# A change to a kernel

A Trainium2 kernel in raw Bass. Each change is traced through the code before it is run; then its result is given, and at the end why.

## The inputs

From the reference program:

~~~python
kernel_name = 'mk_seq_preln_d1_jaxref_r8_f879c2'
~~~

The reference program's inputs, by name, type and shape:

~~~text
L0_attn_x: float32 [8, 512, 128]
L0_attn_w_qkv: float32 [384, 128]
L0_attn_w_proj: float32 [128, 128]
L0_attn_q_norm_w: float32 [8]
L0_attn_k_norm_w: float32 [8]
L0_ffn_signatures_raw: float32 [64, 128]
L0_ffn_knot_values: float32 [8]
L0_ffn_temperature: float32 [1]
L0_ffn_compress_w1: float32 [128, 32]
L0_ffn_compress_b1: float32 [32]
L0_ffn_compress_w2: float32 [32, 2]
L0_ffn_compress_b2: float32 [2]
L0_ffn_spline_w1: float32 [64, 2, 16]
L0_ffn_spline_b1: float32 [64, 16]
L0_ffn_spline_w2: float32 [64, 16, 1]
L0_ffn_spline_b2: float32 [64, 1]
L0_ffn_directions: float32 [64, 128]
L0_ffn_norm_gamma: float32 [128]
L0_ffn_norm_beta: float32 [128]
L0_ffn_output_scale: float32 [1]
~~~

## The kernel

This version passes the check below. Parts that the changes do not touch are left out, as marked.

~~~python
from contextlib import ExitStack
import numpy as np
import concourse.bass as bass
from concourse import mybir
F32 = mybir.dt.float32
BF16 = mybir.dt.bfloat16
ALU = mybir.AluOpType
ACT = mybir.ActivationFunctionType
AX = mybir.AxisListType
P = 128
B, T, D = 8, 512, 128
H, HD = 16, 8
TT = T // P
NT = B * TT
NQ = H // 4
NP = 3
ROWS = 6 * HD
SROWS = ROWS + NP
Q_PARTS = (0, 0, 0, 1, 1, 2)
K_PARTS = (0, 1, 2, 0, 1, 0)
SLOTS = 5
SW = 1024
VW = 32
NTILE, TPC, NCL = 64, 8, 8
GRID, COMP, KNOTS = 16, 32, 8
NSC = NCL + NTILE + COMP
NG = TT * NCL
LINKS = 23
TABW = 4 * GRID + 1 + D
EPS_LN, EPS_RMS = 1e-5, 1e-6
SCALE = HD ** -0.5
THETA = 32.0
BIG = 3.0e38
MASKED = -1.0e30
SAFE = 70.0
G = 16
C_ID = 0
C_MASK = C_ID + P
C_COS = C_MASK + P
C_SIN = C_COS + TT * HD
C_STEP = C_SIN + TT * HD
C_J = C_STEP + KNOTS
C_PREF = C_J + KNOTS
C_EPS = C_PREF + 8
NCONST = C_EPS + 2
V_QW = 0
V_KW = V_QW + HD
V_KNOT = V_KW + HD
V_TEMP = V_KNOT + KNOTS
V_B1 = V_TEMP + 1
V_W2 = V_B1 + COMP
V_B2 = V_W2 + 2 * COMP
V_GAM = V_B2 + 2
V_BET = V_GAM + D
V_OS = V_BET + D
NVEC = V_OS + 1
# ... lines 57 to 63 left out
def build(nc, x_d, wqkv_d, wproj_d, sig_d, cw1_d, tab_d, vec_d, const_d, out_d):
    with ExitStack() as ctx:
        def sb(name, shape, dt=F32):
            return ctx.enter_context(nc.sbuf_tensor(name, shape, dt))
        def psum(name, shape):
            return ctx.enter_context(nc.psum_tensor(name, shape, F32))
        def sem(name):
            return ctx.enter_context(nc.semaphore(name))
# ... lines 72 to 76 left out
        vec = sb("vec", [P, NVEC])
# ... lines 78 to 132 left out
        comp = sb("comp", [P, 2, NT])
        mag = sb("mag", [P, NT])
        st6c = sb("st6c", [P, NT, 6])
        mvc = sb("mvc", [P, NT, 2])
        lnrc = sb("lnrc", [P, 6, NT])
# ... lines 138 to 141 left out
        scratch = nc.dram_tensor("stacks", [B, 2, H, 6, HD, T], BF16, kind="Internal").ap()
        (const_in, w_in, x0_in, x1_in, xr_in, out_done, scr_done,
         wsc_ready, rope_ready, zeros_ready,
         stat1, mv1, ln1, r01, nw1, xn_ready, t1_done, xnT_done, z_done, z_copied, sq_done,
         ss_done, lnq, rq0, nwq, rq_done, zn_done, rope_a, rope_b, qkr_done,
         kt_done, p1_done, rest_done, p2_done, parts_done,
         s_ready, exp_done, masks_ready, v_moved, v_ready, pv_done, o_copied, ot_done, rec_done, on_done,
         op_done, onT_done, pr_done, x1_done,
         stat2, mv2, ln2, r02, nw2, xf1_ready, xf_stored, xt_done, xfT_done, sc_done, sc_copied,
         beyond_ready, smax_ready, smax_read, nmax_step, nmax_ready, shift_ps, shift_ready, shift_in,
         prep_dve, tail_dve, tail_pool, ex_done, gate_step, u7_ready, line_step, line_ready, sel_ready, hot_ready, hot_done,
         hotT_ready, got_done, got_copied, hid_ready, gelu_done, prod_ready, cpre_ready, tanh_done,
         stat3, mv3, ln3, r03, nw3, yn_ready, ygb_ready, out_ready) = [sem(n) for n in (
            "const_in w_in x0_in x1_in xr_in out_done scr_done "
            "wsc_ready rope_ready zeros_ready "
            "stat1 mv1 ln1 r01 nw1 xn_ready t1_done xnT_done z_done z_copied sq_done "
            "ss_done lnq rq0 nwq rq_done zn_done rope_a rope_b qkr_done "
            "kt_done p1_done rest_done p2_done parts_done "
            "s_ready exp_done masks_ready v_moved v_ready pv_done o_copied ot_done rec_done on_done "
            "op_done onT_done pr_done x1_done "
            "stat2 mv2 ln2 r02 nw2 xf1_ready xf_stored xt_done xfT_done sc_done sc_copied "
            "beyond_ready smax_ready smax_read nmax_step nmax_ready shift_ps shift_ready shift_in "
            "prep_dve tail_dve tail_pool ex_done gate_step u7_ready line_step line_ready sel_ready hot_ready hot_done "
            "hotT_ready got_done got_copied hid_ready gelu_done prod_ready cpre_ready tanh_done "
            "stat3 mv3 ln3 r03 nw3 yn_ready ygb_ready out_ready").split()]
        stack_in = [sem(f"stack_in{j}") for j in range(NQ)]
        hidf = hid[:, :, :, :].rearrange("p b t n -> p (b t) n")
        gotf = got[:, :, :, :].rearrange("p b t n -> p (b t) n")
        prod0 = zn[:, :, :].rearrange("p t (a n) -> p (t a) n", n=COMP)
        prod1 = qkr[:, :, :, :].rearrange("p t k (a n) -> p (t k a) n", n=COMP)
        m01 = rest[:, :, :].rearrange("p a (t n) -> p a t n", n=GRID)
        xsf = xs[:, :, :, :].rearrange("p b t d -> p (b t) d")
        xff = xf[:, :, :, :].rearrange("p b t d -> p (b t) d")
# ... lines 175 to 180 left out
        eps_ln = const[:, C_EPS:C_EPS + 1]
        eps_rms = const[:, C_EPS + 1:C_EPS + 2]
        block = ctx.enter_context(nc.Block())
        def over_batches(eng, body):
            for b in range(2):
                body(b)
            with eng.Fori(2, B - 3) as b:
                body(b)
            for b in range(B - 3, B + 2):
                body(b)
        def either(eng, main):
            eng.wait_ge(beyond_ready, 1)
            far = eng.value_load(beyond[0:1, 0:1], min_val=0, max_val=1)
            with eng.If(far > 0):
                main(True)
            with eng.Else():
                main(False)
        def place(b):
            return b if isinstance(b, int) else 2
        def later(i, n):
            return i >= n if isinstance(i, int) else True
        @block.sync
        def _(sp):
            sp.dma_start(const[:, :], const_d).then_inc(const_in, 16)
            sp.dma_start(xs[:, 0], x_d[0].rearrange("(t p) d -> p t d", p=P)).then_inc(x0_in, 16)
            sp.dma_start(vec[:, :], vec_d.broadcast_to([P, NVEC])).then_inc(w_in, 16)
            sp.dma_start(wqkv[:, :], wqkv_d).then_inc(w_in, 16)
            sp.dma_start(xs[:, 1], x_d[1].rearrange("(t p) d -> p t d", p=P)).then_inc(x1_in, 16)
            sp.dma_start(sig[:, :], sig_d).then_inc(w_in, 16)
            sp.dma_start(wproj[:, :], wproj_d).then_inc(w_in, 16)
            sp.dma_start(wsc[:, NCL + NTILE:NSC], cw1_d).then_inc(w_in, 16)
            sp.dma_start(tab[0:NTILE, :], tab_d).then_inc(w_in, 16)
            sp.dma_start(tab[NTILE:P, :], tab_d).then_inc(w_in, 16)
            for i in range(2, B):
                sp.dma_start(xs[:, i], x_d[i].rearrange("(t p) d -> p t d", p=P)).then_inc(xr_in, 16)
            def store_parts(i):
                for qk, rows in enumerate((Q_PARTS, K_PARTS)):
                    sp.wait_ge(parts_done, i * 2 + (qk + 1))
                    for r in range(6):
                        sp.dma_start(scratch[i, qk, :, r], parts[:, qk, rows[r], :]).then_inc(scr_done, 16)
            def load_stack(i, j):
                if later(i, 1):
                    sp.wait_ge(s_ready, (i - 1) * (NQ * SLOTS) + (j + 1) * SLOTS)
                for qk, st in ((0, stq), (1, stk)):
                    for hh in range(2):
                        h = 4 * j + 2 * hh
                        sp.dma_start(st[64 * hh:64 * hh + ROWS, j],
                                     scratch[i, qk, h:h + 2].rearrange("g r d t -> (r d) g t"))\
                          .then_inc(stack_in[j], 16)
            def load_stacks(i):
                sp.wait_ge(scr_done, (i + 1) * (12 * 16))
                for j in range(NQ):
                    load_stack(i, j)
            store_parts(0)
            sp.wait_ge(zeros_ready, 2)
            load_stacks(0)
            store_parts(1)
            def body(b):
                k = place(b)
                if k < B - 1:
                    load_stacks(b + 1)
                if k < B - 2:
                    store_parts(b + 2)
            over_batches(sp, body)
            for k in range(NT // G):
                sp.wait_ge(out_ready, k + 1)
                nb = G // TT
                for i in range(k * nb, (k + 1) * nb):
                    sp.dma_start(out_d[i].rearrange("(t p) d -> p t d", p=P), xs[:, i]).then_inc(out_done, 16)
            sp.wait_ge(out_done, B * 16)
        @block.tensor
        def _(pe):
            def transposes(dst, srcs):
                for t, s in enumerate(srcs):
# ... lines 255 to 270 left out
            def qk_transposed(i, qk):
                if qk == 0:
                    pe.wait_ge(qkr_done, i + 1)
                    pe.wait_ge(z_copied, (i + 1 if later(i, 1) else 2) * TT)
                    if later(i, 4):
                        pe.wait_ge(got_copied, 2 * i - 6)
                    if isinstance(i, int) and i == 1:
                        pe.wait_ge(rest_done, 2)
                else:
                    pe.wait_ge(rest_done, 2 * i + 1)
                transposes(psA, [qkr[:, t, qk, :] for t in range(TT)]).then_inc(kt_done, 1)
            def maxima(b, j):
                n = b * NQ + j
# ... lines 284 to 384 left out
            def body(b, exact):
                k = place(b)
                for s in range(NQ * SLOTS):
                    j = s // SLOTS
                    jj = (j + 1) % NQ
                    if exact and s % SLOTS == 0:
                        if j < NQ - 1 and k < B:
                            maxima(b, jj)
                        elif j == NQ - 1 and k < B - 1:
                            maxima(b + 1, jj)
                    if j < NQ - 1 and k < B:
                        scores(b, jj, s % SLOTS)
                    elif j == NQ - 1 and k < B - 1:
                        scores(b + 1, jj, s % SLOTS)
                    if s % SLOTS > 0 and k < B:
                        attend(b, j, (0, 2, 1, 3)[s % SLOTS - 1])
                    if k < B - 2:
                        if s == 1:
                            norm_transposed(b + 2)
                        if s in (3, 5, 7, 9):
                            project(b + 2, (s - 3) // 2)
                        if s == 17:
                            qk_transposed(b + 2, 0)
                        if s == 19:
                            qk_transposed(b + 2, 1)
                    if k >= 2:
                        if s == 11:
                            hot_transposed(b - 2)
                        if s in (13, 15):
                            gather(b - 2, (s - 13) // 2)
                    if 1 <= k <= B:
                        if s == 1:
                            quad_transposed(b - 1, 3, on_done, b * NQ - 1)
                        if s == 3:
                            heads_transposed(b - 1)
                        if s == 5:
                            output_projection(b - 1)
                        if s == 10:
                            router_transposed(b - 1, *((on_done, b * NQ + 1) if k < B else (x1_done, b)))
                        if s == 12:
                            router_scores(b - 1)
                    if k < B:
                        if s == 7:
                            quad_transposed(b, 0, x1_done if k >= 1 else None, b)
                        if s == 14:
                            if k >= 1:
                                quad_transposed(b, 1, sc_copied, b)
                            else:
                                quad_transposed(b, 1, on_done, 1)
                        if s == 17:
                            quad_transposed(b, 2, on_done, b * NQ + 2)
# ... lines 436 to 447 left out
            def main(exact):
                if exact:
                    maxima(0, 0)
                for s in range(SLOTS):
                    scores(0, 0, s)
                over_batches(pe, lambda b: body(b, exact))
            either(pe, main)
        @block.scalar
        def _(act):
            nc.scalar.preload_act_table_set("natural_log_exp_and_others")
            def rsqrt_start(out, tmp, in_, scale, eps, log_sem, done_sem, i):
                nc.scalar.activation(tmp, in_, ACT.Ln, bias=eps, scale=scale).then_inc(log_sem, 1)
                act.wait_ge(log_sem, i + 1)
                nc.scalar.activation(out, tmp, ACT.Exp, scale=-0.5).then_inc(done_sem, 1)
            def norm1(i):
                act.wait_ge(mv1, i + 1)
                rsqrt_start(lnr[:, 1, :], lnr[:, 0, :], mv[:, :, 1], 1.0, eps_ln, ln1, r01, i)
            def norm2(i):
                act.wait_ge(mv2, i + 1)
                rsqrt_start(lnrb[:, 1, :], lnrb[:, 0, :], mvb[:, :, 1], 1.0, eps_ln, ln2, r02, i)
            def norm_heads(i):
                act.wait_ge(ss_done, 2 * i + 2)
                rsqrt_start(rr[:, 1, :], rr[:, 5, :], rr[:, 0, :], 1.0 / HD, eps_rms, lnq, rq0, i)
            def copy_projected(i, t):
                act.wait_ge(z_done, i * TT + (t + 1))
                if t == 0 and later(i, 1):
                    act.wait_ge(zn_done, i)
                    act.wait_ge(v_moved, i)
                nc.scalar.activation(zqk[:, t, :], psA[:, 0:2 * D], ACT.Copy)
                nc.scalar.activation(vtok[:, 0, t, :], psA[:, 2 * D:3 * D], ACT.Copy).then_inc(z_copied, 1)
            def exponentials(b, j, s):
                g = b * (NQ * SLOTS) + (j * SLOTS + s)
                act.wait_ge(s_ready, g + 1)
                if s == 0 and later(b * NQ + j, 2):
                    act.wait_ge(pv_done, b * NQ + (j - 1))
                nc.scalar.activation(pt[:, j % 2, s * SW:(s + 1) * SW], psS[:, (j * SLOTS + s) % 2, :],
                                     ACT.Exp).then_inc(exp_done, 1)
            def gate_exp(i, r):
                if r == 0:
                    act.wait_ge(sc_copied, i + 1)
                    if later(i, 1):
                        act.wait_ge(u7_ready, 2 * i)
                    nc.scalar.activation(ex[:, :].rearrange("p (t c) -> p t c", c=NCL), sc[:, :, 0:NCL], ACT.Exp,
                                         scale=nrt[:, 0:1]).then_inc(ex_done, 1)
                else:
                    act.wait_ge(sel_ready, i + 1)
                    nc.scalar.activation(ex[:, :], sel[:, :], ACT.Exp, scale=nrt[:, 0:1]).then_inc(ex_done, 1)
            def copy_hot(i):
                act.wait_ge(hot_done, i + 1)
                nc.scalar.activation(hotT[:, :], psA[:, 0:2 * P], ACT.Copy).then_inc(hotT_ready, 1)
            def copy_got(i, a):
                act.wait_ge(got_done, 2 * i + (a + 1))
                src = psA[:, :].rearrange("p (t n) -> p t n", t=2)
                nc.scalar.activation(got[:, i, a:TT:2, :], src[:, :, 0:TABW], ACT.Copy).then_inc(got_copied, 1)
            def load_shift(b, j):
                n = b * NQ + j
                act.wait_ge(shift_ready, n + 1)
                for c in range(4):
                    hh, gg = c // 2, c % 2
                    act.dma_start(stq[64 * hh + ROWS:64 * hh + SROWS, j, gg, :], shift[c * NP:(c + 1) * NP, :])\
                       .then_inc(shift_in, 16)
            def body(b, exact):
                k = place(b)
                for s in range(NQ * SLOTS):
                    j = s // SLOTS
                    jj = (j + 1) % NQ
                    if exact and s % SLOTS == 0:
                        if j < NQ - 1 and k < B:
                            load_shift(b, jj)
                        elif j == NQ - 1 and k < B - 1:
                            load_shift(b + 1, jj)
                    if j < NQ - 1 and k < B:
                        exponentials(b, jj, s % SLOTS)
                    elif j == NQ - 1 and k < B - 1:
                        exponentials(b + 1, jj, s % SLOTS)
                    if k < B - 2:
                        if s in (3, 5, 7, 9):
                            copy_projected(b + 2, (s - 3) // 2)
                        if s == 11:
                            norm_heads(b + 2)
                    if k < B - 3 and s == 8:
                        norm1(b + 3)
                    if k >= 2:
                        if s == 12:
                            copy_hot(b - 2)
                        if s in (13, 15):
                            copy_got(b - 2, (s - 13) // 2)
                    if 1 <= k <= B:
                        if s == 4:
                            act.wait_ge(op_done, b)
                            nc.scalar.activation(turned[:, :], psC[:, :], ACT.Copy).then_inc(onT_done, 1)
                        if s == 7:
                            norm2(b - 1)
                        if s == 11:
                            act.wait_ge(xt_done, b)
                            nc.scalar.activation(turned[:, :], psC[:, :], ACT.Copy).then_inc(xfT_done, 1)
                        if s == 14:
                            gate_exp(b - 1, 0)
                        if s == 19:
                            gate_exp(b - 1, 1)
            act.wait_ge(const_in, 16)
            norm1(0)
            for t in range(TT):
                copy_projected(0, t)
            norm1(1)
            norm_heads(0)
            for t in range(TT):
# ... lines 555 to 557 left out
            def main(exact):
                if exact:
                    load_shift(0, 0)
                for s in range(SLOTS):
                    exponentials(0, 0, s)
                over_batches(act, lambda b: body(b, exact))
            either(act, main)
            act.wait_ge(hid_ready, B)
            nc.scalar.activation(hidf, hidf, ACT.Gelu).then_inc(gelu_done, 1)
            act.wait_ge(cpre_ready, 1)
            nc.scalar.activation(comp[:, :, :], comp[:, :, :], ACT.Tanh).then_inc(tanh_done, 1)
            for k in range(NT // G):
                act.wait_ge(mv3, k + 1)
                c = slice(k * G, (k + 1) * G)
                rsqrt_start(lnrc[:, 1, c], lnrc[:, 0, c], mvc[:, c, 1], 1.0, eps_ln, ln3, r03, k)
        @block.vector
        def _(dve):
            ncv = nc.vector
            def prepare():
                dve.wait_ge(const_in, 16)
                dve.wait_ge(w_in, 7 * 16)
                n = [0]
                def link(ins):
                    n[0] += 1
                    ins.then_inc(prep_dve, 1)
                    dve.wait_ge(prep_dve, n[0])
                ncv.tensor_scalar(sg[:, 0], sig[:, :], 0.3, None, ALU.is_gt)
                link(ncv.tensor_scalar(sg[:, 1], sig[:, :], -0.3, None, ALU.is_lt))
# ... lines 586 to 593 left out
                link(ncv.tensor_scalar(sg[:, 0, 0:NCL], csum[:, 0], 0.0, None, ALU.is_lt))
                ncv.tensor_tensor(wsc[:, 0:NCL], csum[:, 1], sg[:, 0, 0:NCL], ALU.subtract).then_inc(wsc_ready, 1)
                link(ncv.tensor_scalar(nrt[:, 0:1], vec[:, V_TEMP:V_TEMP + 1], 1e-6, None, ALU.add))
                link(ncv.reciprocal(nrt[:, 1:2], nrt[:, 0:1]))
# ... lines 598 to 624 left out
            def stats(src, st, m, stat_sem, mv_sem, i):
# ... lines 626 to 632 left out
                ins.then_inc(mv_sem, 1)
            def refine(v_in, scale, eps, r, buf, nw, i):
                ncv.tensor_scalar(buf[:, 2, :], v_in, scale, eps, ALU.mult, ALU.add)
                ncv.tensor_tensor(buf[:, 3, :], r, r, ALU.mult).then_inc(nw, 1)
                dve.wait_ge(nw, 3 * i + 1)
                ncv.scalar_tensor_tensor(buf[:, 2, :], buf[:, 2, :], -0.5, buf[:, 3, :], ALU.mult, ALU.mult)\
                   .then_inc(nw, 1)
                dve.wait_ge(nw, 3 * i + 2)
                return ncv.scalar_tensor_tensor(buf[:, 4, :], buf[:, 2, :], 1.5, r, ALU.add, ALU.mult)\
                    .then_inc(nw, 1)
# ... lines 643 to 648 left out
            def norm1(i):
                dve.wait_ge(r01, i + 1)
                refine(mv[:, :, 1], 1.0, EPS_LN, lnr[:, 1, :], lnr, nw1, i)
                dve.wait_ge(nw1, 3 * i + 3)
                if later(i, 1):
                    dve.wait_ge(t1_done, i)
                for t in range(TT):
                    ins = ncv.tensor_scalar(xn[:, t, :], xs[:, i, t, :], mv[:, t, 0:1], lnr[:, 4, t:t + 1],
                                            ALU.subtract, ALU.mult)
                ins.then_inc(xn_ready, 1)
# ... lines 659 to 663 left out
            def head_sums(i, a):
# ... lines 665 to 673 left out
                ncv.tensor_reduce(rr[:, 0, a * n:(a + 1) * n], sq[:, ts, :].rearrange("p t (g d) -> p (t g) d", d=HD),
                                  axis=AX.X, op=ALU.add).then_inc(ss_done, 1)
            def head_norm(i):
                dve.wait_ge(rq0, i + 1)
# ... lines 678 to 697 left out
            def split(i, qk):
                dve.wait_ge(kt_done, 2 * i + (qk + 1))
                if qk == 0 and later(i, 1):
                    dve.wait_ge(scr_done, 12 * 16 * i)
                    dve.wait_ge(parts_done, 2 * i)
                ncv.tensor_copy(parts[:, qk, 0, :], psA[:, :]).then_inc(p1_done, 1)
                dve.wait_ge(p1_done, 2 * i + (qk + 1))
                ncv.tensor_tensor(rest[:, qk, :], psA[:, :], parts[:, qk, 0, :], ALU.subtract).then_inc(rest_done, 1)
                dve.wait_ge(rest_done, 2 * i + (qk + 1))
                ncv.tensor_copy(parts[:, qk, 1, :], rest[:, qk, :]).then_inc(p2_done, 1)
# ... lines 708 to 770 left out
            def copy_scores(i):
                dve.wait_ge(sc_done, i + 1)
                if later(i, 1):
                    dve.wait_ge(hid_ready, i)
                    dve.wait_ge(ex_done, 2 * i)
                ncv.tensor_copy(sc[:, :, :].rearrange("p t n -> p (t n)"), psC[:, 0:TT * NSC]).then_inc(sc_copied, 1)
            def link(ins, i, n):
                ins.then_inc(gate_step, 1)
                dve.wait_ge(gate_step, i * LINKS + n)
            def gates_start(i, r):
                n = r * 12
                dve.wait_ge(ex_done, 2 * i + (r + 1))
                link(ncv.tensor_scalar(ex[:, :], ex[:, :], 1.0, None, ALU.add), i, n + 1)
                link(ncv.reciprocal(gate[:, :], ex[:, :]), i, n + 2)
                ncv.tensor_scalar(u7[:, :], gate[:, :], float(KNOTS - 1), None, ALU.mult).then_inc(u7_ready, 1)
            def gates_finish(i, r, dst):
                n = r * 12
                shape = [P, NG, KNOTS]
                dve.wait_ge(u7_ready, 2 * i + (r + 1))
                link(ncv.tensor_tensor(step[:, :, :], u7[:, :].unsqueeze(2).broadcast_to(shape),
                                       const[:, C_STEP:C_STEP + KNOTS].unsqueeze(1).broadcast_to(shape),
                                       ALU.is_ge), i, n + 3)
                link(ncv.tensor_tensor(cell[:, :, :], step[:, :, 0:KNOTS - 1], step[:, :, 1:KNOTS], ALU.subtract),
                     i, n + 4)
                dve.wait_ge(line_ready, 2 * i + (r + 1))
                link(ncv.tensor_tensor(cell[:, :, :], cell[:, :, :], line[:, :, :], ALU.mult), i, n + 5)
                link(ncv.tensor_reduce(gate[:, :], cell[:, :, :], axis=AX.X, op=ALU.add), i, n + 6)
# ... lines 798 to 805 left out
            def choose_cluster(i):
# ... lines 807 to 811 left out
                ncv.tensor_reduce(sel[:, :].rearrange("p (t a) -> p t a", a=TPC), s4, axis=AX.X, op=ALU.add)\
                   .then_inc(sel_ready, 1)
            def choose_tile(i):
                gates_finish(i, 1, hot_t)
                c3 = hot_c[:, :].rearrange("p (t c) -> p t c", c=NCL)
                t3 = hot_t[:, :].rearrange("p (t c) -> p t c", c=NCL)
                if later(i, 1):
                    dve.wait_ge(hot_done, i)
                ncv.tensor_tensor(hot[:, :, :].rearrange("p t (c a) -> p t c a", c=NCL),
                                  c3.unsqueeze(3).broadcast_to([P, TT, NCL, TPC]),
                                  t3.unsqueeze(2).broadcast_to([P, TT, NCL, TPC]), ALU.mult).then_inc(hot_ready, 1)
            def body(b, exact):
                k = place(b)
                for s in range(NQ * SLOTS):
                    j = s // SLOTS
                    jj = (j + 1) % NQ
                    if exact and s % SLOTS == 0:
                        if j < NQ - 1 and k < B:
# ... lines 830 to 883 left out
                        if k < B - 2:
                            split(b + 2, 0)
                        if k < B:
                            normalise(b, 2)
                    if s == 19 and k < B - 2:
                        split(b + 2, 1)
            norm1_stats(0)
            norm1(0)
            copy_norm(0)
            prepare()
            norm1_stats(1)
            head_sums(0, 0)
            head_sums(0, 1)
# ... lines 897 to 907 left out
            norm1_stats(2)
            rotate_sum(1)
            norm1(2)
            split(1, 0)
            split(1, 1)
            def main(exact):
                if exact:
                    maxima(0, 0)
                over_batches(dve, lambda b: body(b, exact))
            either(dve, main)
            n = [0]
            def link(ins):
                n[0] += 1
                ins.then_inc(tail_dve, 1)
                dve.wait_ge(tail_dve, n[0])
            dve.wait_ge(prod_ready, 2)
            ncv.tensor_reduce(comp[:, 0, :], prod0, axis=AX.X, op=ALU.add)
            link(ncv.tensor_reduce(comp[:, 1, :], prod1, axis=AX.X, op=ALU.add))
            link(ncv.tensor_tensor(comp[:, :, :], comp[:, :, :],
                                   vec[:, V_B2:V_B2 + 2].unsqueeze(2).broadcast_to([P, 2, NT]), ALU.add))
            cpre = ncv.tensor_copy(mag[:, :], comp[:, 0, :])
            cpre.then_inc(cpre_ready, 1)
            dve.wait_ge(tanh_done, 1)
            dve.wait_ge(got_copied, 2 * B)
            w1 = gotf[:, :, 0:2 * GRID].rearrange("p t (a n) -> p a t n", a=2)
            for a in range(2):
                ins = ncv.tensor_tensor(m01[:, a], w1[:, a], comp[:, a, :].unsqueeze(2).broadcast_to([P, NT, GRID]),
                                        ALU.mult)
            link(ins)
            link(ncv.tensor_tensor(m01[:, 0], m01[:, 0], m01[:, 1], ALU.add))
            link(ncv.tensor_tensor(m01[:, 0], m01[:, 0], gotf[:, :, 2 * GRID:3 * GRID], ALU.add))
            link(ncv.tensor_scalar(m01[:, 0], m01[:, 0], 0.0, None, ALU.max))
            link(ncv.tensor_tensor(m01[:, 1], m01[:, 0], gotf[:, :, 3 * GRID:4 * GRID], ALU.mult))
            link(ncv.tensor_reduce(mag[:, :], m01[:, 1], axis=AX.X, op=ALU.add))
            link(ncv.tensor_tensor(mag[:, :], mag[:, :], gotf[:, :, 4 * GRID], ALU.add))
            link(ncv.tensor_scalar(mag[:, :], mag[:, :], vec[:, V_OS:V_OS + 1], None, ALU.mult))
            def spline_out(k):
                c = slice(k * G, (k + 1) * G)
                direction = gotf[:, c, 4 * GRID + 1:TABW]
                link(ncv.tensor_tensor(direction, direction, mag[:, c].unsqueeze(2).broadcast_to([P, G, D]), ALU.mult))
                link(ncv.tensor_tensor(xff[:, c, :], xff[:, c, :], direction, ALU.add))
                for t in range(k * G, (k + 1) * G):
                    ins = ncv.bn_stats(st6c[:, t, :], xff[:, t, :])
                ins.then_inc(stat3, 1)
                dve.wait_ge(stat3, k + 1)
                for t in range(k * G, (k + 1) * G):
                    ins = ncv.bn_aggr(mvc[:, t, :], st6c[:, t, :])
                ins.then_inc(mv3, 1)
            def norm3(k):
                c = slice(k * G, (k + 1) * G)
                dve.wait_ge(r03, k + 1)
                refine(mvc[:, c, 1], 1.0, EPS_LN, lnrc[:, 1, c], lnrc[:, :, c], nw3, k)
                dve.wait_ge(nw3, 3 * k + 3)
                for t in range(k * G, (k + 1) * G):
                    ins = ncv.tensor_scalar(xff[:, t, :], xff[:, t, :], mvc[:, t, 0:1], lnrc[:, 4, t:t + 1],
                                            ALU.subtract, ALU.mult)
                ins.then_inc(yn_ready, 1)
            def residual_out(k):
                c = slice(k * G, (k + 1) * G)
                dve.wait_ge(ygb_ready, k + 1)
                ncv.tensor_tensor(xsf[:, c, :], xsf[:, c, :], xff[:, c, :], ALU.add).then_inc(out_ready, 1)
            for k in range(NT // G):
                spline_out(k)
                norm3(k)
            for k in range(NT // G):
                residual_out(k)
        @block.gpsimd
        def _(pool):
            ncg = nc.gpsimd
            one = const[:, C_J + 1:C_J + 2].unsqueeze(1)
            ncg.memset(stk[:, :, :, :], 1.0)
            ncg.memset(stq[:, :, :, :], 0.0)
            ncg.memset(vaug[:, :, :, :], 0.0).then_inc(zeros_ready, 1)
            pool.wait_ge(const_in, 16)
            pool.wait_ge(zeros_ready, 1)
            ncg.memset(vaug[:, :, :, HD:HD + 1], 1.0).then_inc(zeros_ready, 1)
            pool.wait_ge(zeros_ready, 2)
            def rotate_sin(i):
                pool.wait_ge(zn_done, i + 1)
                if later(i, 1):
                    pool.wait_ge(qkr_done, i)
                half = HD // 2
                for a, c in ((0, half), (half, 0)):
# ... lines 991 to 993 left out
            def split(i, qk):
                n = 2 * i + (qk + 1)
                pool.wait_ge(p2_done, n)
                ncg.tensor_tensor(parts[:, qk, 2, :], rest[:, qk, :], parts[:, qk, 1, :], ALU.subtract)\
                   .then_inc(parts_done, 1)
            def values(b, j):
                if later(b, 1):
                    pool.wait_ge(pv_done, b * NQ + (j - (NQ - 1)))
                pool.wait_ge(v_moved, b + 1)
                v = vtok[:, 1, :, 32 * j:32 * j + 32].rearrange("p t (c d) -> p t c d", d=HD)
                ncg.tensor_tensor(vaug[:, :, 4 * j:4 * j + 4, 0:HD], v,
                                  one.unsqueeze(1).broadcast_to([P, TT, 4, HD]), ALU.mult)\
                   .then_inc(v_ready, 1)
            def move_values(i):
                pool.wait_ge(z_copied, (i + 1) * TT)
                if later(i, 1):
                    pool.wait_ge(v_ready, i * NQ)
                ncg.tensor_tensor(vtok[:, 1], vtok[:, 0], one.broadcast_to([P, TT, D]), ALU.mult).then_inc(v_moved, 1)
            def lines(i, r):
                n = 2 * (2 * i + r)
                shape = [P, NG, KNOTS - 1]
                pool.wait_ge(u7_ready, 2 * i + (r + 1))
                ncg.tensor_tensor(line[:, :, :], u7[:, :].unsqueeze(2).broadcast_to(shape),
                                  const[:, C_J:C_J + KNOTS - 1].unsqueeze(1).broadcast_to(shape), ALU.subtract)\
                   .then_inc(line_step, 1)
                pool.wait_ge(line_step, n + 1)
                ncg.tensor_tensor(line[:, :, :], line[:, :, :], dk[:, :].unsqueeze(1).broadcast_to(shape), ALU.mult)\
                   .then_inc(line_step, 1)
                pool.wait_ge(line_step, n + 2)
                ncg.tensor_tensor(line[:, :, :], line[:, :, :],
                                  vec[:, V_KNOT:V_KNOT + KNOTS - 1].unsqueeze(1).broadcast_to(shape), ALU.add)\
                   .then_inc(line_ready, 1)
            def hidden(i):
                pool.wait_ge(sc_copied, i + 1)
                ncg.tensor_tensor(hid[:, i], sc[:, :, NCL + NTILE:NSC],
                                  vec[:, V_B1:V_B1 + COMP].unsqueeze(1).broadcast_to([P, TT, COMP]), ALU.add)\
                   .then_inc(hid_ready, 1)
            def store_xf(i):
                pool.wait_ge(xf1_ready, i + 1)
                ncg.tensor_tensor(xf[:, i], xf1[:, :, :], one.broadcast_to([P, TT, D]), ALU.mult).then_inc(xf_stored, 1)
            def body(b):
                k = place(b)
                if 1 <= k < B:
                    values(b, 3)
                if k < B - 1:
                    move_values(b + 1)
                if k >= 2:
                    lines(b - 2, 1)
                if k < B - 1:
                    values(b + 1, 0)
                if 1 <= k <= B:
                    store_xf(b - 1)
                if k < B - 1:
                    values(b + 1, 1)
                if k < B - 2:
                    rotate_sin(b + 2)
                if 1 <= k <= B:
                    hidden(b - 1)
                if k < B - 1:
                    values(b + 1, 2)
                if 1 <= k <= B:
                    lines(b - 1, 0)
                if k < B - 2:
                    split(b + 2, 0)
                    split(b + 2, 1)
            pool.wait_ge(rope_ready, 1)
            move_values(0)
            for j in range(NQ):
                values(0, j)
            for i in range(2):
                rotate_sin(i)
                split(i, 0)
                split(i, 1)
            over_batches(pool, body)
            pool.wait_ge(gelu_done, 1)
            for a, prod in enumerate((prod0, prod1)):
                w2 = vec[:, V_W2 + a * COMP:V_W2 + (a + 1) * COMP]
                ncg.tensor_tensor(prod, hidf, w2.unsqueeze(1).broadcast_to([P, NT, COMP]), ALU.mult)\
                   .then_inc(prod_ready, 1)
            for k in range(NT // G):
                c = slice(k * G, (k + 1) * G)
                pool.wait_ge(yn_ready, k + 1)
                ncg.tensor_tensor(xff[:, c, :], xff[:, c, :],
                                  vec[:, V_GAM:V_GAM + D].unsqueeze(1).broadcast_to([P, G, D]), ALU.mult)\
                   .then_inc(tail_pool, 1)
                pool.wait_ge(tail_pool, k + 1)
                ncg.tensor_tensor(xff[:, c, :], xff[:, c, :],
                                  vec[:, V_BET:V_BET + D].unsqueeze(1).broadcast_to([P, G, D]), ALU.add)\
                   .then_inc(ygb_ready, 1)
def shape_constants():
    c = np.zeros((P, NCONST), np.float32)
    p = np.arange(P)
    c[:, C_ID:C_ID + P] = np.eye(P)
    c[:, C_MASK:C_MASK + P] = np.where(p[None, :] >= p[:, None], 0.0, MASKED)
    freqs = np.float32(THETA) ** (-np.arange(0, HD, 2, dtype=np.float32) / HD)
# ... lines 1089 to 1100 left out
def kernel(**inputs):
# ... lines 1102 to 1122 left out
    args = [nc.dram_tensor(k, v.shape, mybir.dt.from_np(v.dtype), kind="ExternalInput").ap()
            for k, v in arrays.items()]
    out = nc.dram_tensor("out", (B, T, D), F32, kind="ExternalOutput").ap()
# ... lines 1126 to 1129 left out
~~~

## The check

Each version is built for the chip and then run in the instruction-level simulator with its race detector on. The run must end, and the outputs must be finite and agree with the reference within bounds. A version can fail by a data race, a semaphore race, a deadlock, NaN or inf, wrong values, a read of memory that it has not written, or a refusal by the build. The simulator fills memory that was never written with NaN and refuses most reads of bytes that still belong to an earlier tile.

## Change 1, to the kernel above

~~~diff
--- before.py
+++ after.py
@@ -33,7 +33,8 @@
 BIG = 3.0e38
 MASKED = -1.0e30
 SAFE = 70.0
-G = 16
+GROUPS = ((0, 4), (4, 6), (6, 8))
+CHUNKS = ((0, 2), (2, 4), (4, 6), (6, 7), (7, 8))
 C_ID = 0
 C_MASK = C_ID + P
 C_COS = C_MASK + P
@@ -149,8 +150,8 @@
          op_done, onT_done, pr_done, x1_done,
          stat2, mv2, ln2, r02, nw2, xf1_ready, xf_stored, xt_done, xfT_done, sc_done, sc_copied,
          beyond_ready, smax_ready, smax_read, nmax_step, nmax_ready, shift_ps, shift_ready, shift_in,
-         prep_dve, tail_dve, tail_pool, ex_done, gate_step, u7_ready, line_step, line_ready, sel_ready, hot_ready, hot_done,
-         hotT_ready, got_done, got_copied, hid_ready, gelu_done, prod_ready, cpre_ready, tanh_done,
+         prep_dve, end_step, scaled, ex_done, gate_step, u7_ready, line_step, line_ready, sel_ready, hot_ready, hot_done,
+         hotT_ready, got_done, got_copied, hid_ready, gelu_done, prod_ready, comp_ready, tanh_done,
          stat3, mv3, ln3, r03, nw3, yn_ready, ygb_ready, out_ready) = [sem(n) for n in (
             "const_in w_in x0_in x1_in xr_in out_done scr_done "
             "wsc_ready rope_ready zeros_ready "
@@ -161,8 +162,8 @@
             "op_done onT_done pr_done x1_done "
             "stat2 mv2 ln2 r02 nw2 xf1_ready xf_stored xt_done xfT_done sc_done sc_copied "
             "beyond_ready smax_ready smax_read nmax_step nmax_ready shift_ps shift_ready shift_in "
-            "prep_dve tail_dve tail_pool ex_done gate_step u7_ready line_step line_ready sel_ready hot_ready hot_done "
-            "hotT_ready got_done got_copied hid_ready gelu_done prod_ready cpre_ready tanh_done "
+            "prep_dve end_step scaled ex_done gate_step u7_ready line_step line_ready sel_ready hot_ready hot_done "
+            "hotT_ready got_done got_copied hid_ready gelu_done prod_ready comp_ready tanh_done "
             "stat3 mv3 ln3 r03 nw3 yn_ready ygb_ready out_ready").split()]
         stack_in = [sem(f"stack_in{j}") for j in range(NQ)]
         hidf = hid[:, :, :, :].rearrange("p b t n -> p (b t) n")
@@ -195,6 +196,8 @@
                 main(True)
             with eng.Else():
                 main(False)
+        def tiles_of(batches):
+            return slice(batches[0] * TT, batches[1] * TT)
         def place(b):
             return b if isinstance(b, int) else 2
         def later(i, n):
@@ -242,10 +245,9 @@
                 if k < B - 2:
                     store_parts(b + 2)
             over_batches(sp, body)
-            for k in range(NT // G):
+            for k, (lo, hi) in enumerate(CHUNKS):
                 sp.wait_ge(out_ready, k + 1)
-                nb = G // TT
-                for i in range(k * nb, (k + 1) * nb):
+                for i in range(lo, hi):
                     sp.dma_start(out_d[i].rearrange("(t p) d -> p t d", p=P), xs[:, i]).then_inc(out_done, 16)
             sp.wait_ge(out_done, B * 16)
         @block.tensor
@@ -499,6 +501,18 @@
                 act.wait_ge(got_done, 2 * i + (a + 1))
                 src = psA[:, :].rearrange("p (t n) -> p t n", t=2)
                 nc.scalar.activation(got[:, i, a:TT:2, :], src[:, :, 0:TABW], ACT.Copy).then_inc(got_copied, 1)
+            def gelu(g):
+                c = tiles_of(GROUPS[g])
+                act.wait_ge(hid_ready, GROUPS[g][1])
+                nc.scalar.activation(hidf[:, c, :], hidf[:, c, :], ACT.Gelu).then_inc(gelu_done, 1)
+            def tanh(g):
+                c = tiles_of(GROUPS[g])
+                act.wait_ge(comp_ready, g + 1)
+                nc.scalar.activation(comp[:, :, c], comp[:, :, c], ACT.Tanh).then_inc(tanh_done, 1)
+            def last_norm(k):
+                c = tiles_of(CHUNKS[k])
+                act.wait_ge(mv3, k + 1)
+                rsqrt_start(lnrc[:, 1, c], lnrc[:, 0, c], mvc[:, c, 1], 1.0, eps_ln, ln3, r03, k)
             def load_shift(b, j):
                 n = b * NQ + j
                 act.wait_ge(shift_ready, n + 1)
@@ -545,6 +559,25 @@
                             gate_exp(b - 1, 0)
                         if s == 19:
                             gate_exp(b - 1, 1)
+                    if (k, s) == (B - 2, 0):
+                        gelu(0)
+                    if (k, s) == (B - 2, 17):
+                        tanh(0)
+                        gelu(1)
+                    if (k, s) == (B - 1, 4):
+                        last_norm(0)
+                    if (k, s) == (B - 1, 9):
+                        last_norm(1)
+                    if (k, s) == (B - 1, 16):
+                        tanh(1)
+                    if (k, s) == (B, 3):
+                        last_norm(2)
+                    if (k, s) == (B, 15):
+                        gelu(2)
+                    if (k, s) == (B + 1, 3):
+                        tanh(2)
+                    if (k, s) == (B + 1, 19):
+                        last_norm(3)
             act.wait_ge(const_in, 16)
             norm1(0)
             for t in range(TT):
@@ -562,14 +595,7 @@
                     exponentials(0, 0, s)
                 over_batches(act, lambda b: body(b, exact))
             either(act, main)
-            act.wait_ge(hid_ready, B)
-            nc.scalar.activation(hidf, hidf, ACT.Gelu).then_inc(gelu_done, 1)
-            act.wait_ge(cpre_ready, 1)
-            nc.scalar.activation(comp[:, :, :], comp[:, :, :], ACT.Tanh).then_inc(tanh_done, 1)
-            for k in range(NT // G):
-                act.wait_ge(mv3, k + 1)
-                c = slice(k * G, (k + 1) * G)
-                rsqrt_start(lnrc[:, 1, c], lnrc[:, 0, c], mvc[:, c, 1], 1.0, eps_ln, ln3, r03, k)
+            last_norm(4)
         @block.vector
         def _(dve):
             ncv = nc.vector
@@ -820,6 +846,66 @@
                 ncv.tensor_tensor(hot[:, :, :].rearrange("p t (c a) -> p t c a", c=NCL),
                                   c3.unsqueeze(3).broadcast_to([P, TT, NCL, TPC]),
                                   t3.unsqueeze(2).broadcast_to([P, TT, NCL, TPC]), ALU.mult).then_inc(hot_ready, 1)
+            n = [0]
+            def chain(ins):
+                n[0] += 1
+                ins.then_inc(end_step, 1)
+                dve.wait_ge(end_step, n[0])
+            def compress(g):
+                c = tiles_of(GROUPS[g])
+                dve.wait_ge(prod_ready, 2 * g + 2)
+                ncv.tensor_reduce(comp[:, 0, c], prod0[:, c, :], axis=AX.X, op=ALU.add)
+                chain(ncv.tensor_reduce(comp[:, 1, c], prod1[:, c, :], axis=AX.X, op=ALU.add))
+                shape = [P, 2, c.stop - c.start]
+                ncv.tensor_tensor(comp[:, :, c], comp[:, :, c],
+                                  vec[:, V_B2:V_B2 + 2].unsqueeze(2).broadcast_to(shape), ALU.add)\
+                   .then_inc(comp_ready, 1)
+            def splines(g):
+                c = tiles_of(GROUPS[g])
+                m0, m1, m = m01[:, 0, c], m01[:, 1, c], mag[:, c]
+                dve.wait_ge(tanh_done, g + 1)
+                dve.wait_ge(got_copied, 2 * GROUPS[g][1])
+                if g == 0:
+                    dve.wait_ge(parts_done, 2 * B)
+                w1 = gotf[:, c, 0:2 * GRID].rearrange("p t (a n) -> p a t n", a=2)
+                for a in range(2):
+                    ins = ncv.tensor_tensor(m01[:, a, c], w1[:, a],
+                                            comp[:, a, c].unsqueeze(2).broadcast_to([P, c.stop - c.start, GRID]),
+                                            ALU.mult)
+                chain(ins)
+                chain(ncv.tensor_tensor(m0, m0, m1, ALU.add))
+                chain(ncv.tensor_tensor(m0, m0, gotf[:, c, 2 * GRID:3 * GRID], ALU.add))
+                chain(ncv.tensor_scalar(m0, m0, 0.0, None, ALU.max))
+                chain(ncv.tensor_tensor(m1, m0, gotf[:, c, 3 * GRID:4 * GRID], ALU.mult))
+                chain(ncv.tensor_reduce(m, m1, axis=AX.X, op=ALU.add))
+                chain(ncv.tensor_tensor(m, m, gotf[:, c, 4 * GRID], ALU.add))
+                chain(ncv.tensor_scalar(m, m, vec[:, V_OS:V_OS + 1], None, ALU.mult))
+            def spline_out(k):
+                c = tiles_of(CHUNKS[k])
+                for t in range(c.start, c.stop):
+                    ins = ncv.scalar_tensor_tensor(xff[:, t, :], gotf[:, t, 4 * GRID + 1:TABW], mag[:, t:t + 1],
+                                                   xff[:, t, :], ALU.mult, ALU.add)
+                chain(ins)
+                for t in range(c.start, c.stop):
+                    ins = ncv.bn_stats(st6c[:, t, :], xff[:, t, :])
+                ins.then_inc(stat3, 1)
+                dve.wait_ge(stat3, k + 1)
+                for t in range(c.start, c.stop):
+                    ins = ncv.bn_aggr(mvc[:, t, :], st6c[:, t, :])
+                ins.then_inc(mv3, 1)
+            def norm3(k):
+                c = tiles_of(CHUNKS[k])
+                dve.wait_ge(r03, k + 1)
+                refine(mvc[:, c, 1], 1.0, EPS_LN, lnrc[:, 1, c], lnrc[:, :, c], nw3, k)
+                dve.wait_ge(nw3, 3 * k + 3)
+                for t in range(c.start, c.stop):
+                    ins = ncv.tensor_scalar(xff[:, t, :], xff[:, t, :], mvc[:, t, 0:1], lnrc[:, 4, t:t + 1],
+                                            ALU.subtract, ALU.mult)
+                ins.then_inc(yn_ready, 1)
+            def residual_out(k):
+                c = tiles_of(CHUNKS[k])
+                dve.wait_ge(ygb_ready, k + 1)
+                ncv.tensor_tensor(xsf[:, c, :], xsf[:, c, :], xff[:, c, :], ALU.add).then_inc(out_ready, 1)
             def body(b, exact):
                 k = place(b)
                 for s in range(NQ * SLOTS):
@@ -887,6 +973,30 @@
                             normalise(b, 2)
                     if s == 19 and k < B - 2:
                         split(b + 2, 1)
+                    if (k, s) == (B - 2, 6):
+                        compress(0)
+                    if (k, s) == (B - 2, 19):
+                        splines(0)
+                    if (k, s) == (B - 1, 2):
+                        spline_out(0)
+                    if (k, s) == (B - 1, 6):
+                        norm3(0)
+                        spline_out(1)
+                    if (k, s) == (B - 1, 10):
+                        norm3(1)
+                    if (k, s) == (B - 1, 12):
+                        compress(1)
+                        residual_out(0)
+                    if (k, s) == (B - 1, 17):
+                        splines(1)
+                    if (k, s) == (B, 1):
+                        spline_out(2)
+                    if (k, s) == (B, 4):
+                        residual_out(1)
+                    if (k, s) == (B, 5):
+                        norm3(2)
+                    if (k, s) == (B, 18):
+                        compress(2)
             norm1_stats(0)
             norm1(0)
             copy_norm(0)
@@ -911,66 +1021,19 @@
             split(1, 0)
             split(1, 1)
             def main(exact):
+                n[0] = 0
                 if exact:
                     maxima(0, 0)
                 over_batches(dve, lambda b: body(b, exact))
             either(dve, main)
-            n = [0]
-            def link(ins):
-                n[0] += 1
-                ins.then_inc(tail_dve, 1)
-                dve.wait_ge(tail_dve, n[0])
-            dve.wait_ge(prod_ready, 2)
-            ncv.tensor_reduce(comp[:, 0, :], prod0, axis=AX.X, op=ALU.add)
-            link(ncv.tensor_reduce(comp[:, 1, :], prod1, axis=AX.X, op=ALU.add))
-            link(ncv.tensor_tensor(comp[:, :, :], comp[:, :, :],
-                                   vec[:, V_B2:V_B2 + 2].unsqueeze(2).broadcast_to([P, 2, NT]), ALU.add))
-            cpre = ncv.tensor_copy(mag[:, :], comp[:, 0, :])
-            cpre.then_inc(cpre_ready, 1)
-            dve.wait_ge(tanh_done, 1)
-            dve.wait_ge(got_copied, 2 * B)
-            w1 = gotf[:, :, 0:2 * GRID].rearrange("p t (a n) -> p a t n", a=2)
-            for a in range(2):
-                ins = ncv.tensor_tensor(m01[:, a], w1[:, a], comp[:, a, :].unsqueeze(2).broadcast_to([P, NT, GRID]),
-                                        ALU.mult)
-            link(ins)
-            link(ncv.tensor_tensor(m01[:, 0], m01[:, 0], m01[:, 1], ALU.add))
-            link(ncv.tensor_tensor(m01[:, 0], m01[:, 0], gotf[:, :, 2 * GRID:3 * GRID], ALU.add))
-            link(ncv.tensor_scalar(m01[:, 0], m01[:, 0], 0.0, None, ALU.max))
-            link(ncv.tensor_tensor(m01[:, 1], m01[:, 0], gotf[:, :, 3 * GRID:4 * GRID], ALU.mult))
-            link(ncv.tensor_reduce(mag[:, :], m01[:, 1], axis=AX.X, op=ALU.add))
-            link(ncv.tensor_tensor(mag[:, :], mag[:, :], gotf[:, :, 4 * GRID], ALU.add))
-            link(ncv.tensor_scalar(mag[:, :], mag[:, :], vec[:, V_OS:V_OS + 1], None, ALU.mult))
-            def spline_out(k):
-                c = slice(k * G, (k + 1) * G)
-                direction = gotf[:, c, 4 * GRID + 1:TABW]
-                link(ncv.tensor_tensor(direction, direction, mag[:, c].unsqueeze(2).broadcast_to([P, G, D]), ALU.mult))
-                link(ncv.tensor_tensor(xff[:, c, :], xff[:, c, :], direction, ALU.add))
-                for t in range(k * G, (k + 1) * G):
-                    ins = ncv.bn_stats(st6c[:, t, :], xff[:, t, :])
-                ins.then_inc(stat3, 1)
-                dve.wait_ge(stat3, k + 1)
-                for t in range(k * G, (k + 1) * G):
-                    ins = ncv.bn_aggr(mvc[:, t, :], st6c[:, t, :])
-                ins.then_inc(mv3, 1)
-            def norm3(k):
-                c = slice(k * G, (k + 1) * G)
-                dve.wait_ge(r03, k + 1)
-                refine(mvc[:, c, 1], 1.0, EPS_LN, lnrc[:, 1, c], lnrc[:, :, c], nw3, k)
-                dve.wait_ge(nw3, 3 * k + 3)
-                for t in range(k * G, (k + 1) * G):
-                    ins = ncv.tensor_scalar(xff[:, t, :], xff[:, t, :], mvc[:, t, 0:1], lnrc[:, 4, t:t + 1],
-                                            ALU.subtract, ALU.mult)
-                ins.then_inc(yn_ready, 1)
-            def residual_out(k):
-                c = slice(k * G, (k + 1) * G)
-                dve.wait_ge(ygb_ready, k + 1)
-                ncv.tensor_tensor(xsf[:, c, :], xsf[:, c, :], xff[:, c, :], ALU.add).then_inc(out_ready, 1)
-            for k in range(NT // G):
-                spline_out(k)
-                norm3(k)
-            for k in range(NT // G):
-                residual_out(k)
+            residual_out(2)
+            splines(2)
+            spline_out(3)
+            spline_out(4)
+            norm3(3)
+            norm3(4)
+            residual_out(3)
+            residual_out(4)
         @block.gpsimd
         def _(pool):
             ncg = nc.gpsimd
@@ -1031,6 +1094,27 @@
             def store_xf(i):
                 pool.wait_ge(xf1_ready, i + 1)
                 ncg.tensor_tensor(xf[:, i], xf1[:, :, :], one.broadcast_to([P, TT, D]), ALU.mult).then_inc(xf_stored, 1)
+            def products(g):
+                c = tiles_of(GROUPS[g])
+                pool.wait_ge(gelu_done, g + 1)
+                if g == 0:
+                    pool.wait_ge(kt_done, 2 * B)
+                for a, prod in enumerate((prod0, prod1)):
+                    w2 = vec[:, V_W2 + a * COMP:V_W2 + (a + 1) * COMP]
+                    ncg.tensor_tensor(prod[:, c, :], hidf[:, c, :],
+                                      w2.unsqueeze(1).broadcast_to([P, c.stop - c.start, COMP]), ALU.mult)\
+                       .then_inc(prod_ready, 1)
+            def scale_shift(k):
+                c = tiles_of(CHUNKS[k])
+                shape = [P, c.stop - c.start, D]
+                pool.wait_ge(yn_ready, k + 1)
+                ncg.tensor_tensor(xff[:, c, :], xff[:, c, :],
+                                  vec[:, V_GAM:V_GAM + D].unsqueeze(1).broadcast_to(shape), ALU.mult)\
+                   .then_inc(scaled, 1)
+                pool.wait_ge(scaled, k + 1)
+                ncg.tensor_tensor(xff[:, c, :], xff[:, c, :],
+                                  vec[:, V_BET:V_BET + D].unsqueeze(1).broadcast_to(shape), ALU.add)\
+                   .then_inc(ygb_ready, 1)
             def body(b):
                 k = place(b)
                 if 1 <= k < B:
@@ -1041,8 +1125,14 @@
                     lines(b - 2, 1)
                 if k < B - 1:
                     values(b + 1, 0)
+                if k == B - 2:
+                    products(0)
+                if k == B - 1:
+                    products(1)
                 if 1 <= k <= B:
                     store_xf(b - 1)
+                if k == B - 1:
+                    scale_shift(0)
                 if k < B - 1:
                     values(b + 1, 1)
                 if k < B - 2:
@@ -1051,8 +1141,13 @@
                     hidden(b - 1)
                 if k < B - 1:
                     values(b + 1, 2)
+                if k == B - 1:
+                    scale_shift(1)
                 if 1 <= k <= B:
                     lines(b - 1, 0)
+                if k == B:
+                    scale_shift(2)
+                    products(2)
                 if k < B - 2:
                     split(b + 2, 0)
                     split(b + 2, 1)
@@ -1065,21 +1160,8 @@
                 split(i, 0)
                 split(i, 1)
             over_batches(pool, body)
-            pool.wait_ge(gelu_done, 1)
-            for a, prod in enumerate((prod0, prod1)):
-                w2 = vec[:, V_W2 + a * COMP:V_W2 + (a + 1) * COMP]
-                ncg.tensor_tensor(prod, hidf, w2.unsqueeze(1).broadcast_to([P, NT, COMP]), ALU.mult)\
-                   .then_inc(prod_ready, 1)
-            for k in range(NT // G):
-                c = slice(k * G, (k + 1) * G)
-                pool.wait_ge(yn_ready, k + 1)
-                ncg.tensor_tensor(xff[:, c, :], xff[:, c, :],
-                                  vec[:, V_GAM:V_GAM + D].unsqueeze(1).broadcast_to([P, G, D]), ALU.mult)\
-                   .then_inc(tail_pool, 1)
-                pool.wait_ge(tail_pool, k + 1)
-                ncg.tensor_tensor(xff[:, c, :], xff[:, c, :],
-                                  vec[:, V_BET:V_BET + D].unsqueeze(1).broadcast_to([P, G, D]), ALU.add)\
-                   .then_inc(ygb_ready, 1)
+            scale_shift(3)
+            scale_shift(4)
 def shape_constants():
     c = np.zeros((P, NCONST), np.float32)
     p = np.arange(P)
~~~

### Trace

1. The hunks, in order.
   - `G` becomes `GROUPS` (batches 0-3, 4-5, 6-7) and `CHUNKS` (0-1, 2-3, 4-5, 6, 7).
   - `tail_dve`, `tail_pool`, `cpre_ready` become `end_step`, `scaled`, `comp_ready`, in both tuple and string. `tiles_of` is added.
   - SP stores by chunk on `out_ready`.
   - ACT gains `gelu`, `tanh`, `last_norm`, called at fixed (k, s) in `body`; only `last_norm(4)` stays after `either`.
   - DVE gains `chain`, `compress`, `splines`, `spline_out`, `norm3`, `residual_out`, most of them inside `body`, with `n[0] = 0` in `main`; the tail shrinks. They touch `comp`, `m01` (over `rest`), `mag`, `gotf`, `xff`, `mvc`, `lnrc`, `xsf`.
   - Pool gains `products` and `scale_shift` in `body`, touching `prod0` (over `zn`), `prod1` (over `qkr`), `hidf` and `xff`. No PSUM bank is touched.

2. Names and trips. The three replaced semaphores stand at equal positions in tuple and string, so no name shifts. `over_batches` gives b = 0, 1, a register for 2-4, then 5, 6, 7, 8, 9. `place` turns the register into 2, so tests against B-2 = 6 up to B+1 = 9 match only unrolled integer trips. Every printed use of `G` is gone.

3. Does `chain` count correctly across two branches? DVE traces `main` twice, once per branch, and `n[0] = 0` restarts each. In a branch: compress 3 × 1, splines 2 × 8, spline_out 3 × 1, or 22. Both branches end at 22, so the tail continues 23 to 30 in `splines(2)` and 31, 32 in the last two chunks whichever ran. The old late redefinition of `link` is gone, so `gates_start` still gets the three-argument one; `prepare` has its own `n`.

4. Aliased `zn` and `qkr`. `products(0)` now runs at Pool b = 6 instead of after everything. Can the attention path still be reading? The last batch prepared is 7, at b = 5 (`qk_transposed(b + 2, ...)`). The line `pool.wait_ge(kt_done, 2 * B)` asks for 16, which is the second transpose of batch 7, the last PE read of `qkr`. PE had waited `qkr_done` 8 there, which follows the rotation reads of `zn`. Closed as far as printed; the rotate bodies are partly left out.

5. Aliased `rest`. `splines(0)` at DVE b = 6, s = 19 writes `m01`. Pool's last reader is `split(7, 1)`, whose increment brings `parts_done` to 16; `dve.wait_ge(parts_done, 2 * B)` covers it. DVE's own splits ended at b = 5. Hidden `maxima` lines cannot be checked for scratch use.

6. Group 0 in time.
   - `gelu(0)`, ACT b = 6 s = 0, needs `hid_ready` 4: `hidden(3)` at Pool b = 4.
   - `products(0)`, Pool b = 6, needs `gelu_done` 1; before it, `values(7, 0)` needs `pv_done` 28 - 3 = 25, the quad (6, 0), attended in PE s = 1 to 4, and `lines(4, 1)` needs `u7_ready` 10.
   - `compress(0)`, DVE s = 6, needs `prod_ready` 2. A cycle would arise only if `gates_start(4, 1)` sat after s = 6 on DVE; that line is left out. PE takes `hot_transposed(b - 2)` at s = 11 and ACT issued the matching exp at s = 19 of the trip before, so an early slot is consistent.
   - `tanh(0)`, ACT s = 17, needs `comp_ready` 1 from s = 6; `splines(0)`, s = 19, needs `tanh_done` 1 and `got_copied` 8, met at ACT b = 5.
   - `gelu(1)` at s = 17 needs `hid_ready` 6 from `hidden(5)` later in Pool b = 6, which waits `sc_copied` 6; PE issues those scores at s = 12. No cycle in the printed lines.

7. Trip b = 7. `spline_out(0)` s = 2 gives `mv3` 1, ACT `last_norm(0)` s = 4 gives `r03` 1, DVE `norm3(0)` s = 6. Then `spline_out(1)`, ACT s = 9, `norm3(1)` s = 10. `compress(1)` s = 12 needs `prod_ready` 4, from `products(1)` on `gelu_done` 2. `residual_out(0)` s = 12 needs `scale_shift(0)`, behind `store_xf(6)`, hence `xf1_ready` 7. Would that come from DVE after s = 12? ACT does `norm2(6)` at s = 7 and waits `xt_done` at s = 11, so xf1 belongs between; the DVE line itself is unseen. `tanh(1)` s = 16 follows `compress(1)`; `splines(1)` s = 17 needs `got_copied` 12, ACT s = 15. `scale_shift(1)` needs `yn_ready` 2 from s = 10, so it does not starve `lines(6, 0)` behind it.

8. Trips b = 8, 9 and the tail.
   - `spline_out(2)` s = 1, `last_norm(2)` ACT s = 3, `residual_out(1)` s = 4 on `ygb_ready` 2, `norm3(2)` s = 5.
   - `gelu(2)` ACT s = 15 needs `hid_ready` 8; `hidden(7)` precedes `lines(7, 0)` on Pool, and the exp feeding `u7_ready` 15 is ACT s = 14, already issued. Pool then does `scale_shift(2)`, `products(2)`; `compress(2)` s = 18 takes `prod_ready` 6.
   - ACT b = 9: `tanh(2)` s = 3, the last `copy_got` s = 15, `last_norm(3)` s = 19 on `mv3` 4, from DVE's tail, which needs only `got_copied` 16 and `tanh_done` 3. `last_norm(4)` serves `norm3(4)`.
   - Chunk indices run 0 to 4 in order on `mv3`, `r03`, `yn_ready`, `ygb_ready`, `out_ready`, so each count has one meaning.

9. Overlap in space. Pool writes `xf` of later batches while DVE updates earlier ones: separate slices. Is chunk data stored first? `store_xf(5)` is Pool b = 6, ahead of `products(1)`; `store_xf(7)` is ahead of `products(2)`. DVE waits on those products before each related `spline_out`; Pool's cores share the partition split. `products(1)` and `compress(0)` use tiles 16-23 and 0-15. `comp`, `lnrc`, `mvc` columns also separate, and `tanh_done` waits order successive groups.

10. Are DVE hazards and arithmetic kept? `compress` waits after the second reduce; the Trainium skill on the Vector engine warns that same-engine read-after-write needs a semaphore or an intervening op, and both are present for the first reduce. `spline_out` waits through `chain` before `bn_stats`. `scalar_tensor_tensor` computes direction × mag + xff, the old two steps, with a `[P, 1]` scalar, legal in SBUF. Pool operands are SBUF only. ACT now alternates Gelu, Tanh and Exp; the Trainium skill on ScalarE says the compiler back end inserts a table load before each activation that needs one.

11. The riskiest new access is the early write over `qkr` and `zn`; `pool.wait_ge(kt_done, 2 * B)` closes it, as the `parts_done` wait does for `rest`. The remaining exposure is a cycle through unseen DVE slots at s = 6 and s = 12, for which nothing printed speaks. The forecast is a pass.

Verdict before the run: it passes the check (chance of passing: 82 in 100).

### Result

The version passed the check.

## Why change 1 passed

A near version deadlocked:

~~~text
DeadlockException: Deadlock detected!
simulate(): machine quiescent with 37 timeline(s) still parked — deadlock:
  core 0 I-11266: parked on SemWait { wait: SyncWait { sync_type: semaphore, id: 184, ant_name: Some("prod_ready"), wait_mode: sem_ge_imm, wait_value: Some(4), wait_reg: None }, receive_overhead_ns: 7 }
  core 0 I-11868: parked on SemWait { wait: SyncWait { sync_type: semaphore, id: 159, ant_name: Some("sc_copied"), wait_mode: sem_ge_imm, wait_value: Some(7), wait_reg: None }, receive_overhead_ns: 35 }
[cut]
~~~

From that version to this one:

~~~diff
--- before.py
+++ after.py
@@ -1128,6 +1128,10 @@
                 if k == B - 2:
                     products(0)
+                if k == B - 1:
+                    products(1)
                 if 1 <= k <= B:
                     store_xf(b - 1)
+                if k == B - 1:
+                    scale_shift(0)
                 if k < B - 1:
                     values(b + 1, 1)
@@ -1139,6 +1143,4 @@
                     values(b + 1, 2)
                 if k == B - 1:
-                    products(1)
-                    scale_shift(0)
                     scale_shift(1)
                 if 1 <= k <= B:
~~~

The likeliest break was a cycle between DVE and Pool in trip b = 7. At s = 12 DVE runs `compress(1)`, which waits `prod_ready` 4, and then `residual_out(0)`, which waits `ygb_ready` 1. Pool supplies both. Pool also runs `hidden(6)` in that trip, which waits `sc_copied` 7, and that comes from DVE's own `copy_scores(6)`.

In the near version `products(1)` and `scale_shift(0)` stood after `hidden(b - 1)`. Of the 37 parked timelines the message prints two waits, and they match: `prod_ready` 4 and `sc_copied` 7. ACT and PE also wait for `sc_copied` 7 in that trip, but on Pool only `hidden(6)` stood between `store_xf(6)` and `products(1)`. DVE's `copy_scores(6)` must therefore lie behind `compress(1)` in its stream; its slot is left out, but PE issues `router_scores(6)` only at its own s = 12. Each engine's next wait needed a later instruction of the other.

Here `products(1)` sits ahead of `store_xf(b - 1)` and `scale_shift(0)` just behind it, both before `hidden(b - 1)`. Moving `products(1)` alone would likely have left the same cycle through `ygb_ready` (not run). The rule comes from the code: an engine's instruction stream passes its waits in order, so a producer must not stand behind a wait that its blocked consumer has yet to satisfy.

On a chip. No chip run of this version is shown, and a pass in the simulator leaves that open.

The trace in hindsight. The forecast was right. Step 7 decided it only in part: it placed `scale_shift(0)` behind `store_xf(6)`, but gave `compress(1)` "from `products(1)` on `gelu_done` 2" without setting `products(1)` against `hidden(6)` on Pool.

Step 6 goes too far in "only if `gates_start(4, 1)`": `values(7, 0)` likely also needs PE past `heads_transposed(b - 1)` at s = 3, whose waits are left out and may need DVE work of the same trip. Step 8 is false in "needs only `got_copied` 16 and `tanh_done` 3": the tail starts with `residual_out(2)`, which waits `ygb_ready` 3, met by Pool at b = 8.

Steps 6 and 7 leaned on left-out slots. The pass settles, for the simulator and the branch that ran, the doubt of step 11 about s = 6 and s = 12.

To carry over. When tail work is moved into a software-pipelined trip, check for each new wait that its producer's queue has no earlier wait that the blocked engine satisfies only later in its own stream.
